# A change to a kernel

A Trainium2 kernel in raw Bass. Each change is traced through the code before it is run; then its result is given, and at the end why.

## The inputs

The reference program's inputs, by name, type and shape:

~~~text
L0_attn_x: float32 [16, 256, 128]
L0_attn_w_qkv: float32 [128, 384]
L0_attn_w_out: float32 [128, 128]
L0_attn_b_out: float32 [128]
L0_attn_proj: float32 [16, 8, 32]
L0_ffn_router_w: float32 [8, 128]
L0_ffn_router_b: float32 [8]
L0_ffn_temperature: float32 [1]
L0_ffn_wg: float32 [8, 128, 256]
L0_ffn_wp: float32 [8, 128, 256]
L0_ffn_wo: float32 [8, 256, 128]
~~~

## The kernel

This version passes the check below. Parts that the changes do not touch are left out, as marked.

~~~python
from contextlib import ExitStack
import concourse.bass as bass
from concourse import mybir
F32 = mybir.dt.float32
I32 = mybir.dt.int32
ALU = mybir.AluOpType
ACT = mybir.ActivationFunctionType
AX_X = mybir.AxisListType.X
P = 128
LN_EPS = 1e-5
DEN_EPS = 1e-6
GATE_EPS = 1e-8
SINKHORN_ITERS = 3
SQRT_TABLE = "sqrt_and_others"
EXP_LN_TABLE = "natural_log_exp_and_others"
F32R = mybir.dt.float32r
def build_program(nc, x, wqT, wkT, wv, w_out, b_out, proj, router_wT, router_b, temperature, w_expert, out):
    D = wv.shape[0]
    NT = x.shape[1] // D
    NB = NT // 2
    HEADS, F = 16, proj.shape[1]
    HD = D // HEADS
    E = router_wT.shape[1]
    FF = w_expert.shape[2] // 3
    FC = FF // P
    FEAT = HEADS * F
    CH = FEAT // P
    HC = HEADS // CH
    VC = HC * HD
    AUG = VC + HC
    TOPK = 2
    ST = 256
    SLOT_TILES = (NT * P * TOPK - E) // ST + E
    GROUP = 4
    NG = NT // GROUP
    RING = 8
    BY_ACT = 2
    ROUTED = 2
    SPLIT = ROUTED + 1
    LOWS = 2 + NB - SPLIT
    LINKS = 8
    EARLY = 8
    slots_x = nc.dram_tensor("slots_x", [SLOT_TILES * ST, D], F32, kind="Internal").ap()
    slots_y = nc.dram_tensor("slots_y", [SLOT_TILES * ST, D], F32, kind="Internal").ap()
    with ExitStack() as ctx:
        def sb(name, shape, dt=F32):
            return ctx.enter_context(nc.sbuf_tensor(name, shape, dt))
        def sem(name):
            return ctx.enter_context(nc.semaphore(name))
        ident = sb("ident", [P, P])
        ones = sb("ones", [P, P])
        earlier = sb("earlier", [P, P])
# ... lines 53 to 63 left out
        wqT_sb, wkT_sb, wv_sb, w_out_sb = (sb(n, [P, D]) for n in ("wqT_sb", "wkT_sb", "wv_sb", "w_out_sb"))
        b_out_sb = sb("b_out_sb", [P, D])
        proj_sb = sb("proj_sb", [P, F])
        proj_diag = sb("proj_diag", [P, HEADS, F])
# ... lines 68 to 70 left out
        router_b_sb = sb("router_b_sb", [P, E])
        temp_sb = sb("temp_sb", [P, 1])
        temp_lim = sb("temp_lim", [P, 1])
        inv_temp = sb("inv_temp", [P, 1])
# ... lines 75 to 91 left out
        W = NT * E
        scores = sb("scores", [P, W])
        row_max, row_sum, row_ln = (sb(n, [P, NT]) for n in ("row_max", "row_sum", "row_ln"))
        row_shift, row_exp, row_log = (sb(n, [P, W]) for n in ("row_shift", "row_exp", "row_log"))
# ... lines 96 to 109 left out
        slot_i = [sb(f"slot_i{k}", [P, NT], I32) for k in range(TOPK)]
        past = sb("past", [P, SLOT_TILES, E])
        expert_f = sb("expert_f", [P, SLOT_TILES])
        expert_i = sb("expert_i", [P, SLOT_TILES], I32)
        w_tile = [sb(f"w_tile{i}", [P, 3 * FF]) for i in range(4)]
        x_tile = [sb(f"x_tile{i}", [P, 2, D]) for i in range(2)]
        xT_tile = [sb(f"xT_tile{i}", [P, ST]) for i in range(2)]
        gate_act = [sb(f"gate_act{i}", [P, FC * ST]) for i in range(2)]
        hidden = [sb(f"hidden{i}", [P, FC, ST]) for i in range(2)]
        y_tile = [sb(f"y_tile{i}", [P, 2, D]) for i in range(2)]
        y_back = sb("y_back", [P, RING, TOPK, D])
        bank = [ctx.enter_context(nc.psum_tensor(f"bank{i}", [P, 512], F32)) for i in range(8)]
        V_BANK, Z_BANK, QT_BANK, KV_BANK, ROUTE_BANK = 0, 1, 5, 6, 7
        ND = CH * AUG
        x_landed = [sem(f"x_landed{g}") for g in range(NG)]
        weights_landed, zeros_landed = sem("weights_landed"), sem("zeros_landed")
        zeros_set, consts_set, ident_set, chunk_mask_set = (
            sem(n) for n in ("zeros_set", "consts_set", "ident_set", "chunk_mask_set"))
        stats_done, moments_done, std_done, rstd_done, shift_done = (
            sem(n) for n in ("stats_done", "moments_done", "std_done", "rstd_done", "shift_done"))
        xn_by_dve, xn_by_act, high_ready, low_ready = (
            sem(n) for n in ("xn_by_dve", "xn_by_act", "high_ready", "low_ready"))
        xnT_ready, xnT_copied, scores_ready, base_added = (
            sem(n) for n in ("xnT_ready", "xnT_copied", "scores_ready", "base_added"))
        diag_ready, w_feat_ready, w_feat_copied = sem("diag_ready"), sem("w_feat_ready"), sem("w_feat_copied")
        xT_staged = [sem(f"xT_staged{i}") for i in range(2)]
        z_ready, z_negmax, z_shifted, feat_ready = (
            sem(n) for n in ("z_ready", "z_negmax", "z_shifted", "feat_ready"))
        v_ready, v_copied, kv_ready, kv_masked = (sem(n) for n in ("v_ready", "v_copied", "kv_ready", "kv_masked"))
        qT_ready, qT_copied, nd_ready, den_step, att_ready = (
            sem(n) for n in ("qT_ready", "qT_copied", "nd_ready", "den_step", "att_ready"))
        attT_ready, attT_copied, proj_ready, acc_added = (
            sem(n) for n in ("attT_ready", "attT_copied", "proj_ready", "acc_added"))
        route_step = sem("route_step")
        row_shifted, row_exped, row_summed, row_lned, row_normed = (
            sem(n) for n in ("row_shifted", "row_exped", "row_summed", "row_lned", "row_normed"))
        cols_in, col_maxed, col_summed, col_lned, col_normed, rows_in = (
            sem(n) for n in ("cols_in", "col_maxed", "col_summed", "col_lned", "col_normed", "rows_in"))
        gates_exped, mask_ready, counts_ready, slots_ready, experts_ready = (
            sem(n) for n in ("gates_exped", "mask_ready", "counts_ready", "slots_ready", "experts_ready"))
        scattered = sem("scattered")
        w_landed = [sem(f"w_landed{i}") for i in range(4)]
        rows_landed = [sem(f"rows_landed{i}") for i in range(2)]
        y_stored = [sem(f"y_stored{i}") for i in range(2)]
        xT_ready, xT_copied, up_ready, relu_done, hidden_ready, y_ready, y_copied = (
            sem(n) for n in ("xT_ready", "xT_copied", "up_ready", "relu_done", "hidden_ready", "y_ready", "y_copied"))
        gathered = [sem(f"gathered{i}") for i in range(RING)]
        row_added = [sem(f"row{k}_added") for k in range(TOPK)]
        out_stored = sem("out_stored")
        N_WEIGHTS = 9
        def routing_tile(j):
            return (j % 2) * NB + j // 2
        def by_tile(t):
            return t[:, :].rearrange("p (i e) -> p i e", e=E)
        def wide(t, n):
            return t[:, :].unsqueeze(2).broadcast_to([P, t.shape[1], n])
        def over_tiles(t, n):
            return t[:, :].unsqueeze(1).broadcast_to([P, n, t.shape[1]])
        def late(v, n):
            return not isinstance(v, int) or v >= n
        def attend_early(engine, step):
            step(-1, -1, 1, back=False, tail=False, route=True)
            step(0, 0, 0, tail=False, route=True)
            for b in range(1, ROUTED):
                step(b, b // 2, b % 2, route=True)
            with engine.Fori(ROUTED // 2, EARLY // 2 - 1) as i:
                step(2 * i, i, 0)
                step(2 * i + 1, i, 1)
            step(EARLY - 2, EARLY // 2 - 1, 0)
            step(EARLY - 1, EARLY // 2 - 1, 1, front=False)
            step(EARLY, EARLY // 2, 0, front=False, back=False)
        def attend_late(step):
            for b in range(EARLY - 1, NB + 1):
                step(b, b // 2, b % 2, front=b + 1 < NB, back=EARLY <= b < NB, tail=b > EARLY)
        def ahead(n, q, r):
            return 4 * q + r + n, q + (r + n) // 4, (r + n) % 4
        def exists(k):
            return not isinstance(k, int) or k < SLOT_TILES
        def experts(engine, step):
            for k in range(4):
                step(k // 4, k % 4)
            last = (SLOT_TILES - 4) // 4
            with engine.Fori(1, last) as q:
                for r in range(4):
                    step(q, r)
            for k in range(4 * last, SLOT_TILES):
                step(k // 4, k % 4)
        block = ctx.enter_context(nc.Block())
        @block.sync
        def _(sp):
# ... lines 200 to 203 left out
            for dst, src in ((wv_sb[:, :], wv), (w_out_sb[:, :], w_out), (b_out_sb[:, :], b_out.broadcast_to([P, D])),
                             (router_b_sb[:, :], router_b.broadcast_to([P, E])),
                             (temp_sb[:, :], temperature.broadcast_to([P, 1]))):
                sp.dma_start(dst, src).then_inc(weights_landed, 16)
            sp.wait_ge(zeros_set, 1)
            ZR = ST * SLOT_TILES // P
            for r in range(0, ZR, 2):
                rows = slots_x.rearrange("(p r) d -> p (r d)", p=P)
                sp.dma_start(rows[:, r * D:(r + 2) * D], zeros[:, :]).then_inc(zeros_landed, 16)
            def stage(f_half, par):
                f = 2 * f_half + par
                sp.wait_ge(z_ready, 4 * (f - 1))
                sp.wait_ge(v_ready, f - 1)
                cols = bass.ds(f * (2 * P), 2 * P)
                sp.dma_start(xT_stage[par][:, :], xnT[:, cols]).then_inc(xT_staged[par], 16)
                sp.dma_start(xT_parts_stage[par][:, :, :].bitcast(F32), xnT_parts[:, :, cols].bitcast(F32))\
                    .then_inc(xT_staged[par], 16)
            sp.wait_ge(xnT_copied, NG)
            sp.wait_ge(low_ready, LOWS)
            with sp.Fori(ROUTED // 2, EARLY // 2 - 1) as i:
# ... lines 224 to 228 left out
            def load_rows(k, q, r):
                if late(k, 2):
                    sp.wait_ge(xT_ready, k - 1)
                sp.dma_start(x_tile[r % 2][:, :, :],
                             xs[bass.ds(k, 1), :, :, :].rearrange("a p t d -> (a p) t d"))\
                    .then_inc(rows_landed[r % 2], 16)
            def load_weights(k, q, r):
                sp.reg_load(expert_reg, expert_i[0:1, bass.ds(k, 1)])
                e = bass.ds(sp.snap(expert_reg, min_val=0, max_val=E - 1), 1)
                if late(k, 4):
                    sp.wait_ge(y_ready, k - 3)
                sp.dma_start(w_tile[r][:, :], w_expert[e, :, :].rearrange("a p n -> (a p) n"))\
                    .then_inc(w_landed[r], 16)
            def store_tile(k, q, r):
                sp.wait_ge(y_copied, k + 1)
                sp.dma_start(ys[bass.ds(k, 1), :, :, :].rearrange("a p t d -> (a p) t d"),
                             y_tile[r % 2][:, :, :]).then_inc(y_stored[r % 2], 16)
            def expert_step(q, r):
                weights, rows = ahead(3, q, r), ahead(4, q, r)
                if exists(weights[0]) and late(weights[0], 4):
                    load_weights(*weights)
                if exists(rows[0]):
                    load_rows(*rows)
                store_tile(*ahead(0, q, r))
# ... lines 253 to 259 left out
            for g in range(NG):
# ... lines 261 to 263 left out
                sp.dma_start(out[:, cols], acc[:, g * GROUP:(g + 1) * GROUP, :].rearrange("p j d -> p (j d)"))\
                    .then_inc(out_stored, 16)
            sp.wait_ge(out_stored, 16 * NG)
        @block.gpsimd
        def _(pool):
            pool.memset(zeros[:, :], 0.0).then_inc(zeros_set, 1)
            pool.memset(ident[:, :], 0.0).then_inc(zeros_set, 1)
            pool.memset(eps_tile[:, :], LN_EPS).then_inc(consts_set, 1)
            pool.memset(ones[:, :], 1.0).then_inc(consts_set, 1)
            pool.memset(head_of_row[:, :], 1.0).then_inc(zeros_set, 1)
            pool.memset(earlier[:, :], 1.0).then_inc(zeros_set, 1)
            pool.memset(scan_keep[:, :, :], 1.0).then_inc(zeros_set, 1)
            for i in range(2):
                pool.memset(v_aug[i][:, :, :, VC:AUG], 1.0).then_inc(consts_set, 1)
            pool.wait_ge(zeros_set, 5)
            pool.affine_select(out=ident[:, :], in_=ident[:, :], compare_op=ALU.not_equal, fill=1.0, base=0,
# ... lines 280 to 282 left out
            pool.affine_select(out=earlier[:, :], in_=earlier[:, :], compare_op=ALU.is_ge, fill=0.0, base=-1,
                               pattern=[[1, P]], channel_multiplier=-1).then_inc(consts_set, 1)
            pool.wait_ge(zeros_set, 6)
            pool.affine_select(out=head_of_row[:, :], in_=head_of_row[:, :], compare_op=ALU.is_ge, fill=0.0,
                               base=HD - 1, pattern=[[HD, HEADS]], channel_multiplier=-1).then_inc(ident_set, 1)
            pool.memset(scan_keep[:, :, 0:1], 0.0).then_inc(consts_set, 1)
            pool.iota(rank_of_expert[:, :], pattern=[[-1, E]], base=E, channel_multiplier=0,
                      allow_small_or_imprecise_dtypes=True).then_inc(consts_set, 1)
            pool.iota(tile_number[:, :, :], pattern=[[1, SLOT_TILES], [0, E]], base=0, channel_multiplier=0,
                      allow_small_or_imprecise_dtypes=True).then_inc(consts_set, 1)
            pool.wait_ge(weights_landed, 16 * N_WEIGHTS)
            for g in range(NG):
                tiles = acc[:, g * GROUP:(g + 1) * GROUP, :]
                pool.wait_ge(xn_by_dve, g + 1)
                pool.wait_ge(xn_by_act, g + 1)
                pool.tensor_tensor(tiles, tiles, xn[:, g * GROUP:(g + 1) * GROUP, :], ALU.add)\
                    .then_inc(base_added, 1)
                pool.wait_ge(base_added, 2 * g + 1)
                pool.tensor_tensor(tiles, tiles, over_tiles(b_out_sb, GROUP), ALU.add).then_inc(base_added, 1)
            for n in range(2):
                pool.wait_ge(high_ready, n + 1)
# ... lines 304 to 312 left out
            pool.wait_ge(slots_ready, TOPK)
            pool.wait_ge(zeros_landed, 16 * (ST * SLOT_TILES // P // 2))
            for j in range(NT):
                i = routing_tile(j)
                for k in range(TOPK):
                    pool.indirect_dma_start(slots_x, bass.IndirectOffsetOnAxis(slot_i[k][:, i:i + 1], 0),
                                            xn[:, j, :], None).then_inc(scattered, 16)
            pool.wait_ge(y_stored[0], 16 * ((SLOT_TILES + 1) // 2))
            pool.wait_ge(y_stored[1], 16 * (SLOT_TILES // 2))
            for j in range(NT):
                i = routing_tile(j)
                if j >= RING:
                    pool.wait_ge(row_added[1], j - RING + 1)
                for k in range(TOPK):
                    pool.indirect_dma_start(y_back[:, j % RING, k, :], None, slots_y,
                                            bass.IndirectOffsetOnAxis(slot_i[k][:, i:i + 1], 0))\
                        .then_inc(gathered[j % RING], 16)
            for r in range(RING):
                pool.wait_ge(gathered[r], 16 * TOPK * (NT // RING))
        CONSTS = 8
        @block.tensor
        def _(pe):
            pe.wait_ge(weights_landed, 16 * N_WEIGHTS)
            pe.wait_ge(diag_ready, 1)
            diag = proj_diag[:, :, :].rearrange("p h f -> p (h f)")
            pe.matmul(bank[2][:, :], wkT_sb[:, :], diag, start=True, stop=True).then_inc(w_feat_ready, 1)
            pe.matmul(bank[3][:, :], wqT_sb[:, :], diag, start=True, stop=True).then_inc(w_feat_ready, 1)
            def transposes(g):
                if g >= 2:
                    pe.wait_ge(xnT_copied, g - 1)
                pe.wait_ge(xn_by_dve, g + 1)
                pe.wait_ge(xn_by_act, g + 1)
                for t in range(GROUP):
                    mm = pe.transpose(bank[g % 2][:, t * P:(t + 1) * P], xn[:, g * GROUP + t, :], ident[:, :])
                mm.then_inc(xnT_ready, 1)
            def router(g):
                pe.wait_ge(xnT_copied, g + 1)
                for t in range(GROUP):
                    j = g * GROUP + t
                    i = routing_tile(j)
                    mm = pe.matmul(bank[ROUTE_BANK][:, i * E:(i + 1) * E], xnT[:, j * P:(j + 1) * P],
                                   router_sb[:, :], start=True, stop=True)
                mm.then_inc(scores_ready, 1)
            pe.wait_ge(ident_set, 1)
            for g in range(NG + 1):
                if g < NG:
                    transposes(g)
                if g >= 1:
                    router(g - 1)
            def xT(f, par, half):
                if isinstance(f, int):
                    return xnT[:, (2 * f + half) * P:(2 * f + half + 1) * P]
                return xT_stage[par][:, half * P:(half + 1) * P]
            def xT_part(f, par, half, part):
                if isinstance(f, int):
                    return xnT_parts[:, part, (2 * f + half) * P:(2 * f + half + 1) * P]
                return xT_parts_stage[par][:, part, half * P:(half + 1) * P]
            def z(n, f, f_half, par):
                if n == 0 and not isinstance(f, int):
                    pe.wait_ge(xT_staged[par], 32 * (f_half + par - ROUTED // 2))
                if late(f, 1):
                    pe.wait_ge(z_shifted, 4 * f + n - 3)
                if not late(f, SPLIT):
                    pe.matmul(bank[Z_BANK + n][:, :], xT(f, par, n % 2), w_feat[:, n // 2, :],
                              start=True, stop=True).then_inc(z_ready, 1)
                    return
                pe.wait_ge(low_ready, LOWS)
                for x_part, w_part in ((0, 0), (0, 1), (1, 0)):
                    mm = pe.matmul(bank[Z_BANK + n][:, :], xT_part(f, par, n % 2, x_part),
                                   w_feat_parts[:, w_part, n // 2, :],
                                   start=(x_part + w_part == 0), stop=(x_part == 1))
                mm.then_inc(z_ready, 1)
            def v(f, par):
                if late(f, 1):
                    pe.wait_ge(v_copied, f)
                for h in range(2):
                    mm = pe.matmul(bank[V_BANK][:, h * P:(h + 1) * P], xT(f, par, h),
                                   wv_sb[:, :], start=True, stop=True)
                mm.then_inc(v_ready, 1)
            def kv(b, par):
                pe.wait_ge(feat_ready, 4 * b + 2)
                pe.wait_ge(v_copied, b + 1)
                if late(b, 1):
                    pe.wait_ge(att_ready, b)
                if isinstance(b, int) and b == EARLY:
                    pe.wait_ge(y_copied, SLOT_TILES)
                for c in range(CH):
                    for h in range(2):
                        mm = pe.matmul(bank[KV_BANK][:, c * AUG:(c + 1) * AUG], feat[par][h][:, c * P:(c + 1) * P],
                                       v_aug[par][:, h, c, :], start=(h == 0), stop=(h == 1))
                mm.then_inc(kv_ready, 1)
            def qT(h, b, par):
                pe.wait_ge(feat_ready, 4 * b + 3 + h)
                if h == 1:
                    pe.wait_ge(qT_copied, 2 * b + 1)
                elif late(b, 2):
                    pe.wait_ge(acc_added, b - 1)
                for c in range(CH):
                    mm = pe.transpose(bank[QT_BANK][:, c * P:(c + 1) * P],
                                      feat[par][2 + h][:, c * P:(c + 1) * P], ident[:, :])
                mm.then_inc(qT_ready, 1)
            def numden(b, par):
                pe.wait_ge(qT_copied, 2 * b + 2)
                pe.wait_ge(kv_masked, b + 1)
                for h in range(2):
                    for c in range(CH):
                        at = ND + (h * CH + c) * AUG
                        mm = pe.matmul(bank[KV_BANK][:, at:at + AUG], qT_sb[h][:, c * P:(c + 1) * P],
                                       kv_sb[par][:, c, :], start=True, stop=True)
                mm.then_inc(nd_ready, 1)
            def attention_T(b):
                pe.wait_ge(att_ready, b + 1)
                for h in range(2):
                    mm = pe.transpose(bank[V_BANK][:, (2 + h) * P:(3 + h) * P], att[:, h * P:(h + 1) * P],
                                      ident[:, :])
                mm.then_inc(attT_ready, 1)
            def project(b, last):
                pe.wait_ge(attT_copied, b + 1)
                if not last:
                    pe.wait_ge(qT_copied, 2 * b + 4)
                for h in range(2):
                    mm = pe.matmul(bank[QT_BANK][:, h * P:(h + 1) * P], attT[:, h * P:(h + 1) * P],
                                   w_out_sb[:, :], start=True, stop=True)
                mm.then_inc(proj_ready, 1)
            def route_link(n):
                part = n % 5
                if n >= 5 * SINKHORN_ITERS:
                    if n == 5 * SINKHORN_ITERS + 1:
                        pe.wait_ge(mask_ready, 1)
                        pe.matmul(bank[ROUTE_BANK][:, 0:W], earlier[:, :], mask[:, :], start=True, stop=True)
                        pe.matmul(bank[ROUTE_BANK][:, W:2 * W], ones[:, :], mask[:, :], start=True, stop=True)\
                            .then_inc(counts_ready, 1)
                elif part == 2:
                    pe.wait_ge(row_normed, n // 5 + 1)
                    for h in range(2):
                        mm = pe.transpose(bank[ROUTE_BANK][:, h * P:(h + 1) * P], row_log[:, h * P:(h + 1) * P],
                                          ident[:, :])
                    mm.then_inc(cols_in, 1)
                elif part == 4:
                    pe.wait_ge(col_normed, n // 5 + 1)
                    for h in range(2):
                        mm = pe.transpose(bank[ROUTE_BANK][:, W + h * P:W + (h + 1) * P],
                                          col_log[:, h * P:(h + 1) * P], ident[:, :])
                    mm.then_inc(rows_in, 1)
            def step(b, b_half, par, front=True, back=True, tail=True, route=False):
                f, f_half, f_par = b + 1, b_half + par, 1 - par
                link = LINKS * f if route else None
                if front:
                    z(0, f, f_half, f_par)
                if route and link >= 1:
                    route_link(link - 1)
                if front:
                    z(1, f, f_half, f_par)
                if route:
                    for n in range(3):
                        route_link(link + n)
                    z(2, f, f_half, f_par)
                if front:
                    v(f, f_par)
                if back:
                    kv(b, par)
                if tail:
                    attention_T(b - 1)
                if back:
                    qT(0, b, par)
                if route:
                    route_link(link + 3)
                    route_link(link + 4)
                    z(3, f, f_half, f_par)
                elif front:
                    z(2, f, f_half, f_par)
                if back:
                    qT(1, b, par)
                if route:
                    route_link(link + 5)
                    route_link(link + 6)
                elif front:
                    z(3, f, f_half, f_par)
                if tail:
                    project(b - 1, last=not back)
                if back:
                    numden(b, par)
            pe.wait_ge(w_feat_copied, 2)
            attend_early(pe, step)
            def rows_T(k, q, r):
                pe.wait_ge(rows_landed[r % 2], 16 * (2 * q + r // 2 + 1))
                if late(k, 2):
                    pe.wait_ge(xT_copied, k - 1)
                for t in range(2):
                    mm = pe.transpose(bank[r % 2][:, t * P:(t + 1) * P], x_tile[r % 2][:, t, :], ident[:, :])
                mm.then_inc(xT_ready, 1)
            def up(k, q, r):
                pe.wait_ge(xT_copied, k + 1)
                pe.wait_ge(w_landed[r], 16 * (q + 1))
                if late(k, 2):
                    pe.wait_ge(hidden_ready, k - 1)
                for half in range(2):
                    for c in range(FC):
                        at = half * FF + c * P
                        mm = pe.matmul(bank[2 + 2 * half + r % 2][:, c * ST:(c + 1) * ST], w_tile[r][:, at:at + P],
                                       xT_tile[r % 2][:, :], start=True, stop=True)
                    mm.then_inc(up_ready, 1)
            def down(k, q, r):
                pe.wait_ge(hidden_ready, k + 1)
                if late(k, 2):
                    pe.wait_ge(y_copied, k - 1)
                for t in range(2):
                    for c in range(FC):
                        at = 2 * FF + c * D
                        mm = pe.matmul(bank[6 + r % 2][:, t * D:(t + 1) * D], hidden[r % 2][:, c, t * P:(t + 1) * P],
                                       w_tile[r][:, at:at + D], start=(c == 0), stop=(c == FC - 1))
                mm.then_inc(y_ready, 1)
            def expert_step(q, r):
                if exists(ahead(2, q, r)[0]):
                    rows_T(*ahead(2, q, r))
                if exists(ahead(1, q, r)[0]):
                    up(*ahead(1, q, r))
                down(*ahead(0, q, r))
            pe.wait_ge(acc_added, EARLY)
            rows_T(0, 0, 0)
            rows_T(1, 0, 1)
            up(0, 0, 0)
            experts(pe, expert_step)
            attend_late(step)
        @block.scalar
        def _(act):
            act.preload_act_table_set(SQRT_TABLE)
            for dst, src in ((router_sb[:, :], router_wT), (proj_sb[:, :], proj), (wkT_sb[:, :], wkT),
                             (wqT_sb[:, :], wqT)):
                act.dma_start(dst, src).then_inc(weights_landed, 16)
            act.wait_ge(consts_set, CONSTS)
            def root(g):
                act.wait_ge(moments_done, g + 1)
                tiles = slice(g * GROUP, (g + 1) * GROUP)
                act.activation(std[:, tiles], moments[:, tiles, 1], ACT.Sqrt, bias=eps_tile[:, :])\
                    .then_inc(std_done, 1)
            def normalise(g):
                act.wait_ge(shift_done, g + 1)
                for j in range((g + 1) * GROUP - BY_ACT, (g + 1) * GROUP):
                    ins = act.activation(xn[:, j, :], acc[:, j, :], ACT.Identity, bias=shift[:, j:j + 1],
                                         scale=rstd[:, j:j + 1])
                ins.then_inc(xn_by_act, 1)
            def copy_xnT(g):
                act.wait_ge(xnT_ready, g + 1)
                act.copy(xnT[:, g * GROUP * P:(g + 1) * GROUP * P], bank[g % 2][:, :]).then_inc(xnT_copied, 1)
            for g in range(NG + 2):
                if g < NG:
                    root(g)
                if 1 <= g <= NG:
                    normalise(g - 1)
                if g >= 2:
                    copy_xnT(g - 2)
                if g == 3:
                    for n in range(2):
                        act.wait_ge(w_feat_ready, n + 1)
                        act.copy(w_feat[:, n, :], bank[2 + n][:, :]).then_inc(w_feat_copied, 1)
            act.preload_act_table_set(EXP_LN_TABLE)
            def features(n, f, par):
                act.wait_ge(z_shifted, 4 * f + n + 1)
                if late(f, 2):
                    if n < 2:
                        act.wait_ge(kv_ready, f - 1)
                    else:
                        act.wait_ge(qT_ready, 2 * f - 4 + n - 1)
                act.activation(feat[par][n][:, :], z_sb[n][:, :], ACT.Exp).then_inc(feat_ready, 1)
            def copy_v(f, par):
                act.wait_ge(v_ready, f + 1)
                if late(f, 2):
                    act.wait_ge(kv_ready, f - 1)
                act.copy(v_aug[par][:, :, :, 0:VC], bank[V_BANK][:, 0:2 * P]
                         .rearrange("p (h c v) -> p h c v", h=2, c=CH)).then_inc(v_copied, 1)
            def copy_qT(h, b):
                act.wait_ge(qT_ready, 2 * b + h + 1)
                if late(b, 1):
                    act.wait_ge(nd_ready, b)
                act.copy(qT_sb[h][:, :], bank[QT_BANK][:, :]).then_inc(qT_copied, 1)
            def copy_attT(b):
                act.wait_ge(attT_ready, b + 1)
                if late(b, 1):
                    act.wait_ge(proj_ready, b)
                act.copy(attT[:, :], bank[V_BANK][:, 2 * P:4 * P]).then_inc(attT_copied, 1)
            def route_link(n):
                it, part = n // 5, n % 5
                if n == 5 * SINKHORN_ITERS:
                    act.wait_ge(rows_in, SINKHORN_ITERS)
                    act.activation(gate_exp[:, :], bank[ROUTE_BANK][:, W:2 * W], ACT.Exp).then_inc(gates_exped, 1)
                elif n < 5 * SINKHORN_ITERS:
                    if part == 0:
                        act.wait_ge(row_shifted, it + 1)
                        act.activation(row_exp[:, :], row_shift[:, :], ACT.Exp).then_inc(row_exped, 1)
                    elif part == 1:
                        act.wait_ge(row_summed, it + 1)
                        act.activation(row_ln[:, :], row_sum[:, :], ACT.Ln).then_inc(row_lned, 1)
                    elif part == 3:
                        act.wait_ge(col_maxed, it + 1)
                        act.activation(col_exp[:, :], bank[ROUTE_BANK][:, 0:W], ACT.Exp, bias=col_negmax[:, :],
                                       accum_out=col_sum[:, :]).then_inc(col_summed, 1)
                        act.wait_ge(col_summed, it + 1)
                        act.activation(col_ln[:, :], col_sum[:, :], ACT.Ln).then_inc(col_lned, 1)
            def step(b, b_half, par, front=True, back=True, tail=True, route=False):
                f, f_par = b + 1, 1 - par
                link = LINKS * f if route else None
                def links(*slots):
                    for n in slots:
                        if route:
                            route_link(link + n)
# ... lines 619 to 642 left out
            def copy_xT(k, q, r):
                act.wait_ge(xT_ready, k + 1)
                if late(k, 2):
                    act.wait_ge(up_ready, 2 * k - 2)
                act.copy(xT_tile[r % 2][:, :], bank[r % 2][:, 0:ST]).then_inc(xT_copied, 1)
            def relu(k, q, r):
                act.wait_ge(up_ready, 2 * k + 1)
                if late(k, 2):
                    act.wait_ge(hidden_ready, k - 1)
                act.activation(gate_act[r % 2][:, :], bank[2 + r % 2][:, :], ACT.Relu).then_inc(relu_done, 1)
            def expert_step(q, r):
                if exists(ahead(2, q, r)[0]):
                    copy_xT(*ahead(2, q, r))
                if exists(ahead(1, q, r)[0]):
                    relu(*ahead(1, q, r))
# ... lines 658 to 663 left out
        def _(dve):
# ... lines 665 to 670 left out
            def statistics(g):
                dve.wait_ge(x_landed[g], 16)
                for t in range(GROUP):
                    ins = dve.bn_stats(stats[:, g * GROUP + t, :], acc[:, g * GROUP + t, :])
                ins.then_inc(stats_done, 1)
                dve.wait_ge(stats_done, g + 1)
                for t in range(GROUP):
                    ins = dve.bn_aggr(moments[:, g * GROUP + t, :], stats[:, g * GROUP + t, :])
                ins.then_inc(moments_done, 1)
            def normalise(g):
                tiles = slice(g * GROUP, (g + 1) * GROUP)
                dve.wait_ge(std_done, g + 1)
                dve.reciprocal(rstd[:, tiles], std[:, tiles]).then_inc(rstd_done, 1)
                dve.wait_ge(rstd_done, g + 1)
                dve.scalar_tensor_tensor(shift[:, tiles], moments[:, tiles, 0], -1.0, rstd[:, tiles],
                                         ALU.mult, ALU.mult).then_inc(shift_done, 1)
                for t in range(GROUP - BY_ACT):
                    j = g * GROUP + t
                    ins = dve.tensor_scalar(xn[:, j, :], acc[:, j, :], moments[:, j, 0:1], rstd[:, j:j + 1],
                                            ALU.subtract, ALU.mult)
                ins.then_inc(xn_by_dve, 1)
            for g in range(NG + 1):
                if g < NG:
                    statistics(g)
                if g >= 1:
                    normalise(g - 1)
                if g == 1:
                    dve.wait_ge(weights_landed, 16 * N_WEIGHTS)
                    dve.wait_ge(ident_set, 2)
                    dve.tensor_tensor(proj_diag[:, :, :], over_tiles(proj_sb, HEADS), wide(head_of_row, F), ALU.mult)\
                        .then_inc(diag_ready, 1)
            def z(n, f, link=None):
                args = bank[Z_BANK + n][:, :].rearrange("p (h f) -> p h f", f=F)
                dve.wait_ge(z_ready, 4 * f + n + 1)
                dve.tensor_reduce(neg_max[n][:, :], args, AX_X, ALU.max, negate=True).then_inc(z_negmax, 1)
                if link is not None:
                    route_link(link + 2 * n)
                dve.wait_ge(z_negmax, 4 * f + n + 1)
                if late(f, 1):
                    dve.wait_ge(feat_ready, 4 * f + n - 3)
                dve.tensor_tensor(z_sb[n][:, :].rearrange("p (h f) -> p h f", f=F), args, wide(neg_max[n], F), ALU.add)\
                    .then_inc(z_shifted, 1)
                if link is not None:
                    route_link(link + 2 * n + 1)
            def mask_kv(b, par):
                dve.wait_ge(kv_ready, b + 1)
                if late(b, 2):
                    dve.wait_ge(nd_ready, b - 1)
                dve.tensor_tensor(kv_sb[par][:, :, :], bank[KV_BANK][:, 0:CH * AUG].rearrange("p (c a) -> p c a", c=CH),
                                  over_tiles(chunk_mask, CH), ALU.mult).then_inc(kv_masked, 1)
            def divide(b):
                nd = bank[KV_BANK][:, ND:ND + 2 * CH * AUG].rearrange("p (c a) -> p c a", a=AUG)
                dve.wait_ge(nd_ready, b + 1)
                dve.tensor_scalar(den[:, :, :], nd[:, :, VC:AUG], DEN_EPS, None, ALU.add).then_inc(den_step, 1)
                dve.wait_ge(den_step, 2 * b + 1)
                dve.reciprocal(inv_den[:, :, :], den[:, :, :]).then_inc(den_step, 1)
# ... lines 727 to 729 left out
                dve.tensor_tensor(att[:, :].rearrange("p (c m d) -> p c m d", c=2 * CH, m=HC),
                                  nd[:, :, 0:VC].rearrange("p c (m d) -> p c m d", m=HC),
                                  inv_den[:, :, :].unsqueeze(3).broadcast_to([P, 2 * CH, HC, HD]), ALU.mult)\
                    .then_inc(att_ready, 1)
            def add_projection(b):
                dve.wait_ge(proj_ready, b + 1)
                if not late(b, 1):
                    dve.wait_ge(base_added, 2 * NG)
                tiles = acc[:, bass.ds(2 * b, 2), :]
                dve.tensor_tensor(tiles, bank[QT_BANK][:, 0:2 * P].rearrange("p (t d) -> p t d", t=2), tiles, ALU.add)\
                    .then_inc(acc_added, 1)
            def combine(g, k):
                if k == 0:
                    dve.wait_ge(acc_added, min((g + 1) * GROUP // 2, EARLY + g - 1))
                for j in range(g * GROUP, (g + 1) * GROUP):
                    if k == 0:
                        dve.wait_ge(gathered[j % RING], 16 * TOPK * (j // RING + 1))
                    else:
                        dve.wait_ge(row_added[0], j + 1)
                    i = routing_tile(j)
                    dve.scalar_tensor_tensor(acc[:, j, :], y_back[:, j % RING, k, :], weight[k][:, i:i + 1],
                                             acc[:, j, :], ALU.mult, ALU.add).then_inc(row_added[k], 1)
            own = [0]
            def settle(ins):
                own[0] += 1
                ins.then_inc(route_step, 1)
                dve.wait_ge(route_step, own[0])
            def choose(k, values):
                settle(dve.tensor_reduce(top[k][:, :], by_tile(values), AX_X, ALU.max))
                settle(dve.tensor_tensor(by_tile(is_best), by_tile(values), wide(top[k], E), ALU.is_equal))
                settle(dve.tensor_tensor(by_tile(ranked), by_tile(is_best), over_tiles(rank_of_expert, NT), ALU.mult))
                settle(dve.tensor_reduce(best_rank[:, :], by_tile(ranked), AX_X, ALU.max))
                settle(dve.tensor_tensor(by_tile(chosen[k]), by_tile(ranked), wide(best_rank, E), ALU.is_equal))
            def route_link(n):
                it, part = n // 5, n % 5
                if n < 5 * SINKHORN_ITERS:
                    if part == 0:
                        if it == 0:
                            src = scores[:, :]
                        else:
                            dve.wait_ge(rows_in, it)
                            src = bank[ROUTE_BANK][:, W:2 * W]
                        src = src.rearrange("p (i e) -> p i e", e=E)
                        settle(dve.tensor_reduce(row_max[:, :], src, AX_X, ALU.max))
                        dve.tensor_tensor(by_tile(row_shift), src, wide(row_max, E), ALU.subtract)\
                            .then_inc(row_shifted, 1)
                    elif part == 1:
                        dve.wait_ge(row_exped, it + 1)
                        dve.tensor_reduce(row_sum[:, :], by_tile(row_exp), AX_X, ALU.add).then_inc(row_summed, 1)
                    elif part == 2:
                        dve.wait_ge(row_lned, it + 1)
                        dve.tensor_tensor(by_tile(row_log), by_tile(row_shift), wide(row_ln, E), ALU.subtract)\
                            .then_inc(row_normed, 1)
                    elif part == 3:
                        dve.wait_ge(cols_in, it + 1)
                        dve.tensor_reduce(col_negmax[:, :], bank[ROUTE_BANK][:, 0:W], AX_X, ALU.max, negate=True)\
                            .then_inc(col_maxed, 1)
                    elif part == 4:
                        dve.wait_ge(col_lned, it + 1)
                        dve.tensor_scalar(col_log[:, :], bank[ROUTE_BANK][:, 0:W], col_negmax[:, :], col_ln[:, :],
                                          ALU.add, ALU.subtract).then_inc(col_normed, 1)
                elif n == 5 * SINKHORN_ITERS:
                    dve.wait_ge(gates_exped, 1)
                    settle(dve.tensor_reduce(gate_sum[:, :], by_tile(gate_exp), AX_X, ALU.add))
                    settle(dve.tensor_scalar(gate_sum[:, :], gate_sum[:, :], GATE_EPS, None, ALU.add))
                    settle(dve.reciprocal(gate_inv[:, :], gate_sum[:, :]))
                    settle(dve.tensor_tensor(by_tile(gates), by_tile(gate_exp), wide(gate_inv, E), ALU.mult))
                    choose(0, gates)
                elif n == 5 * SINKHORN_ITERS + 1:
                    settle(dve.scalar_tensor_tensor(rest[:, :], chosen[0][:, :], -4.0, gates[:, :], ALU.mult, ALU.add))
                    choose(1, rest)
                    dve.tensor_tensor(mask[:, :], chosen[0][:, :], chosen[1][:, :], ALU.add).then_inc(mask_ready, 1)
                elif n == 5 * SINKHORN_ITERS + 2:
                    place()
                elif n == 5 * SINKHORN_ITERS + 3:
                    settle(dve.tensor_tensor(top_sum[:, :], top[0][:, :], top[1][:, :], ALU.add))
                    settle(dve.tensor_scalar(top_sum[:, :], top_sum[:, :], GATE_EPS, None, ALU.add))
                    settle(dve.reciprocal(top_inv[:, :], top_sum[:, :]))
                    for k in range(TOPK):
                        settle(dve.tensor_tensor(weight[k][:, :], top[k][:, :], top_inv[:, :], ALU.mult))
            def place():
# ... lines 811 to 827 left out
                for k in range(TOPK):
                    settle(dve.tensor_tensor(picked[k][:, :], chosen[k][:, :], position[:, :], ALU.mult))
                    settle(dve.tensor_reduce(slot_f[k][:, :], by_tile(picked[k]), AX_X, ALU.add))
                    dve.tensor_copy(slot_i[k][:, :], slot_f[k][:, :]).then_inc(slots_ready, 1)
                settle(dve.tensor_tensor(past[:, :, :], tile_number[:, :, :], over_tiles(tiles_end, SLOT_TILES), ALU.is_ge))
                settle(dve.tensor_reduce(expert_f[:, :], past[:, :, :], AX_X, ALU.add))
                dve.tensor_scalar(expert_i[:, :], expert_f[:, :], float(E - 1), None, ALU.min).then_inc(experts_ready, 1)
            def step(b, b_half, par, front=True, back=True, tail=True, route=False, group=None):
                f = b + 1
                link = LINKS * f if route else None
                if tail:
                    divide(b - 1)
                if front:
                    z(0, f, link)
                    z(1, f, link)
                if back:
                    mask_kv(b, par)
                if group is not None:
                    combine(group, 0)
                if front:
                    z(2, f, link)
                if group is not None:
                    combine(group, 1)
                if front:
                    z(3, f, link)
                if tail:
                    if group is not None:
                        dve.wait_ge(row_added[TOPK - 1], (group + 1) * GROUP)
                    add_projection(b - 1)
            def high(whole, part):
                dve.tensor_copy(part, whole).then_inc(high_ready, 1)
            for n in range(2):
                dve.wait_ge(w_feat_copied, n + 1)
                high(w_feat[:, n, :], w_feat_parts[:, 0, n, :])
            for lo, hi in ((SPLIT * 2 * P, (NG - 1) * GROUP * P), ((NG - 1) * GROUP * P, NT * P)):
                dve.wait_ge(xnT_copied, hi // (GROUP * P))
                high(xnT[:, lo:hi], xnT_parts[:, 0, lo:hi])
            dve.wait_ge(chunk_mask_set, 1 + 2 * HC)
            dve.wait_ge(consts_set, CONSTS)
            settle(dve.tensor_scalar(temp_lim[:, :], temp_sb[:, :], 0.1, None, ALU.max))
            settle(dve.reciprocal(inv_temp[:, :], temp_lim[:, :]))
            dve.wait_ge(scores_ready, NG)
            settle(dve.tensor_tensor(by_tile(scores), bank[ROUTE_BANK][:, 0:W].rearrange("p (i e) -> p i e", e=E),
                                     over_tiles(router_b_sb, NT), ALU.add))
            settle(dve.tensor_scalar(scores[:, :], scores[:, :], inv_temp[:, :], None, ALU.mult))
            attend_early(dve, step)
            def multiply(k, q, r):
                dve.wait_ge(relu_done, k + 1)
                dve.wait_ge(up_ready, 2 * k + 2)
                if late(k, 2):
                    dve.wait_ge(y_ready, k - 1)
                dve.tensor_tensor(hidden[r % 2][:, :, :].rearrange("p c s -> p (c s)"), bank[4 + r % 2][:, :],
                                  gate_act[r % 2][:, :], ALU.mult).then_inc(hidden_ready, 1)
            def copy_y(k, q, r):
                dve.wait_ge(y_ready, k + 1)
                if late(k, 2):
                    dve.wait_ge(y_stored[r % 2], 16 * (2 * q + r // 2))
                dve.tensor_copy(y_tile[r % 2][:, :, :].rearrange("p t d -> p (t d)"), bank[6 + r % 2][:, 0:2 * D])\
                    .then_inc(y_copied, 1)
            def expert_step(q, r):
                if exists(ahead(1, q, r)[0]):
                    multiply(*ahead(1, q, r))
                copy_y(*ahead(0, q, r))
            multiply(0, 0, 0)
            experts(dve, expert_step)
            def late_step(b, b_half, par, front, back, tail):
                group = b - EARLY if EARLY <= b < EARLY + NG else None
                step(b, b_half, par, front=front, back=back, tail=tail, group=group)
            attend_late(late_step)
            for g in range(NB + 1 - EARLY, NG):
                combine(g, 0)
                combine(g, 1)
def kernel(L0_attn_x, L0_attn_w_qkv, L0_attn_w_out, L0_attn_b_out, L0_attn_proj, L0_ffn_router_w, L0_ffn_router_b,
# ... lines 901 to 905 left out
    B, T, D = x.shape
    NT = B * T // P
    w_qkv = np.asarray(L0_attn_w_qkv)
    wg, wp, wo = (np.asarray(a) for a in (L0_ffn_wg, L0_ffn_wp, L0_ffn_wo))
    E, _, FF = wg.shape
# ... lines 911 to 926 left out
    args = [nc.dram_tensor(n, a.shape, mybir.dt.from_np(a.dtype), kind="ExternalInput").ap() for n, a in arrays.items()]
    out = nc.dram_tensor("out_dram", (P, NT * D), F32, kind="ExternalOutput").ap()
# ... lines 929 to 933 left out
~~~

## The check

Each version is built for the chip and then run in the instruction-level simulator with its race detector on. The run must end, and the outputs must be finite and agree with the reference within bounds. A version can fail by a data race, a semaphore race, a deadlock, NaN or inf, wrong values, a read of memory that it has not written, or a refusal by the build. The simulator fills memory that was never written with NaN and refuses most reads of bytes that still belong to an earlier tile. The race detector takes semaphore waits and drains, with what follows from them, as order. Queue order serves between TensorE's matmuls and transposes, except in the row-tile case below; on another engine it does not order a compute instruction's write after an earlier compute instruction's read, whatever the distance. It also counts as data races, when nothing orders them, two engines on one PSUM bank and 32-partition quadrant, reads included; two matmuls from different row tiles of one tiling mode into one bank and quadrant; and two Pool instructions in which different Q7 cores both read or both write the same 16 partitions, the cores being counted from each operand's start partition. A wait on an engine's compute instruction covers its earlier compute instructions. Most reads of SBUF or PSUM bytes last written under another tensor's name are refused, padding included.

## Change 1, to the kernel above

~~~diff
--- before.py
+++ after.py
@@ -122,7 +122,8 @@
         V_BANK, Z_BANK, QT_BANK, KV_BANK, ROUTE_BANK = 0, 1, 5, 6, 7
         ND = CH * AUG
         x_landed = [sem(f"x_landed{g}") for g in range(NG)]
-        weights_landed, zeros_landed = sem("weights_landed"), sem("zeros_landed")
+        feature_weights_landed, weights_landed, zeros_landed = (
+            sem(n) for n in ("feature_weights_landed", "weights_landed", "zeros_landed"))
         zeros_set, consts_set, ident_set, chunk_mask_set = (
             sem(n) for n in ("zeros_set", "consts_set", "ident_set", "chunk_mask_set"))
         stats_done, moments_done, std_done, rstd_done, shift_done = (
@@ -156,7 +157,7 @@
         gathered = [sem(f"gathered{i}") for i in range(RING)]
         row_added = [sem(f"row{k}_added") for k in range(TOPK)]
         out_stored = sem("out_stored")
-        N_WEIGHTS = 9
+        N_FEATURE_WEIGHTS, N_WEIGHTS = 4, 5
         def routing_tile(j):
             return (j % 2) * NB + j // 2
         def by_tile(t):
@@ -332,11 +333,14 @@
         CONSTS = 8
         @block.tensor
         def _(pe):
-            pe.wait_ge(weights_landed, 16 * N_WEIGHTS)
-            pe.wait_ge(diag_ready, 1)
-            diag = proj_diag[:, :, :].rearrange("p h f -> p (h f)")
-            pe.matmul(bank[2][:, :], wkT_sb[:, :], diag, start=True, stop=True).then_inc(w_feat_ready, 1)
-            pe.matmul(bank[3][:, :], wqT_sb[:, :], diag, start=True, stop=True).then_inc(w_feat_ready, 1)
+            def feature_weights():
+                pe.wait_ge(diag_ready, 1)
+                diag = proj_diag[:, :, :].rearrange("p h f -> p (h f)")
+                pe.matmul(bank[2][:, :], wkT_sb[:, :], diag, start=True, stop=True).then_inc(w_feat_ready, 1)
+                pe.matmul(bank[3][:, :], wqT_sb[:, :], diag, start=True, stop=True).then_inc(w_feat_ready, 1)
+            def keep_warm(n):
+                for _ in range(n):
+                    pe.matmul(bank[4][:, 0:P], ones[:, :], ones[:, :], start=True, stop=True)
             def transposes(g):
                 if g >= 2:
                     pe.wait_ge(xnT_copied, g - 1)
@@ -353,12 +357,17 @@
                     mm = pe.matmul(bank[ROUTE_BANK][:, i * E:(i + 1) * E], xnT[:, j * P:(j + 1) * P],
                                    router_sb[:, :], start=True, stop=True)
                 mm.then_inc(scores_ready, 1)
+            pe.wait_ge(consts_set, CONSTS)
+            keep_warm(24)
             pe.wait_ge(ident_set, 1)
-            for g in range(NG + 1):
-                if g < NG:
-                    transposes(g)
+            pe.wait_ge(feature_weights_landed, 16 * N_FEATURE_WEIGHTS)
+            for g in range(NG):
+                transposes(g)
                 if g >= 1:
                     router(g - 1)
+                    keep_warm(2)
+                if g == 1:
+                    feature_weights()
             def xT(f, par, half):
                 if isinstance(f, int):
                     return xnT[:, (2 * f + half) * P:(2 * f + half + 1) * P]
@@ -436,7 +445,9 @@
                 mm.then_inc(proj_ready, 1)
             def route_link(n):
                 part = n % 5
-                if n >= 5 * SINKHORN_ITERS:
+                if n < 0:
+                    router(NG - 1)
+                elif n >= 5 * SINKHORN_ITERS:
                     if n == 5 * SINKHORN_ITERS + 1:
                         pe.wait_ge(mask_ready, 1)
                         pe.matmul(bank[ROUTE_BANK][:, 0:W], earlier[:, :], mask[:, :], start=True, stop=True)
@@ -459,7 +470,7 @@
                 link = LINKS * f if route else None
                 if front:
                     z(0, f, f_half, f_par)
-                if route and link >= 1:
+                if route:
                     route_link(link - 1)
                 if front:
                     z(1, f, f_half, f_par)
@@ -539,7 +550,7 @@
             act.preload_act_table_set(SQRT_TABLE)
             for dst, src in ((router_sb[:, :], router_wT), (proj_sb[:, :], proj), (wkT_sb[:, :], wkT),
                              (wqT_sb[:, :], wqT)):
-                act.dma_start(dst, src).then_inc(weights_landed, 16)
+                act.dma_start(dst, src).then_inc(feature_weights_landed, 16)
             act.wait_ge(consts_set, CONSTS)
             def root(g):
                 act.wait_ge(moments_done, g + 1)
@@ -695,7 +706,7 @@
                 if g >= 1:
                     normalise(g - 1)
                 if g == 1:
-                    dve.wait_ge(weights_landed, 16 * N_WEIGHTS)
+                    dve.wait_ge(feature_weights_landed, 16 * N_FEATURE_WEIGHTS)
                     dve.wait_ge(ident_set, 2)
                     dve.tensor_tensor(proj_diag[:, :, :], over_tiles(proj_sb, HEADS), wide(head_of_row, F), ALU.mult)\
                         .then_inc(diag_ready, 1)
@@ -765,6 +776,11 @@
                 if n < 5 * SINKHORN_ITERS:
                     if part == 0:
                         if it == 0:
+                            dve.wait_ge(scores_ready, NG)
+                            settle(dve.tensor_tensor(
+                                by_tile(scores), bank[ROUTE_BANK][:, 0:W].rearrange("p (i e) -> p i e", e=E),
+                                over_tiles(router_b_sb, NT), ALU.add))
+                            settle(dve.tensor_scalar(scores[:, :], scores[:, :], inv_temp[:, :], None, ALU.mult))
                             src = scores[:, :]
                         else:
                             dve.wait_ge(rows_in, it)
@@ -864,12 +880,9 @@
                 high(xnT[:, lo:hi], xnT_parts[:, 0, lo:hi])
             dve.wait_ge(chunk_mask_set, 1 + 2 * HC)
             dve.wait_ge(consts_set, CONSTS)
+            dve.wait_ge(weights_landed, 16 * N_WEIGHTS)
             settle(dve.tensor_scalar(temp_lim[:, :], temp_sb[:, :], 0.1, None, ALU.max))
             settle(dve.reciprocal(inv_temp[:, :], temp_lim[:, :]))
-            dve.wait_ge(scores_ready, NG)
-            settle(dve.tensor_tensor(by_tile(scores), bank[ROUTE_BANK][:, 0:W].rearrange("p (i e) -> p i e", e=E),
-                                     over_tiles(router_b_sb, NT), ALU.add))
-            settle(dve.tensor_scalar(scores[:, :], scores[:, :], inv_temp[:, :], None, ALU.mult))
             attend_early(dve, step)
             def multiply(k, q, r):
                 dve.wait_ge(relu_done, k + 1)
~~~

### Trace

**Step 1. Hunks in order.**
- Semaphores: `feature_weights_landed` is added.
- Constants: `N_WEIGHTS = 9` becomes `N_FEATURE_WEIGHTS, N_WEIGHTS = 4, 5`.
- PE head: the wait on `weights_landed` goes. The two matmuls into `bank[2]` and `bank[3]` move into `feature_weights()`. `keep_warm(n)` writes `bank[4][:, 0:P]` from `ones`.
- PE loop: new waits on `consts_set` and `feature_weights_landed`. The loop shrinks to `range(NG)`, so `router(NG - 1)` leaves it. `feature_weights()` runs at g = 1.
- PE `route_link`: n < 0 runs `router(NG - 1)`.
- PE `step`: `if route:` replaces `if route and link >= 1:`, between z(0) and z(1).
- ACT: its four loads increment the new semaphore.
- DVE: the wait before `proj_diag` uses the new semaphore. The `scores` computation moves into `route_link(0)`. A wait on `weights_landed` precedes `temp_lim`.

**Step 2. Sizes.** The transposes of `row_log` cover W = 2·P = 256 columns. With the bank layout this fits NT = 32 and E = 8, so NG = 8, NB = 16 and SLOT_TILES = 39. What follows needs only that NG is even, so that group NG−1 uses `bank[1]`.

**Step 3. Semaphore counts.** ACT issues four loads, giving 64 = 16·4. SP's printed loop issues five to `weights_landed`, giving 80 = 16·5. The old total of nine matches 4 + 5. Pool's wait is `16 * N_WEIGHTS` = 80, which covers `b_out_sb`, an SP load. Each wait asks for the full total of its semaphore, so no partial sum can satisfy it.

**Step 4. Who now orders each weight on PE?** `router_sb`, `wkT_sb` and `wqT_sb` are ACT loads, and PE waits for 64 before the loop. `proj_sb` is read by DVE after its own wait for 64. `wv_sb` and `w_out_sb` have lost PE's direct wait. Does v(0) read `wv_sb` too early? In step(-1), PE runs `route_link(link + n)` for n = 0, 1, 2 before `v`. Link 2 has `pe.wait_ge(row_normed, n // 5 + 1)`, that is 1. DVE increments `row_normed` only after `dve.wait_ge(weights_landed, 16 * N_WEIGHTS)`. The order follows through DVE, and `w_out_sb` is read later still. `router_b_sb` and `temp_sb` are read by DVE after that same wait.

**Step 5. `keep_warm`.** `ones` is written by Pool. The printed `consts_set` increments are eps, ones, two `v_aug`, `earlier`, `scan_keep` and two iotas, which makes 8 = CONSTS, so the wait needs all of them. `bank[4]` is Z_BANK + 3. Its first reader on another engine is DVE's z(3), which waits `z_ready` 4 and so follows PE's z(3), which itself follows every warm-up matmul in PE order. The operands are fp32 with 128 rows and an output of 128 columns, inside one bank.

**Step 6. Can the moved feature weights block?** At g = 1 PE runs transposes(1), router(0), keep_warm(2) and then waits `diag_ready`. router(0) needs `xnT_copied` 1, which ACT gives at its g = 2 after normalise(1). That needs `shift_done` 2 from DVE at g = 2, and nothing there depends on the feature matmuls. DVE's diag at g = 1 needs only loads and `ident_set`. ACT at g = 3 runs copy_xnT(1), then waits `w_feat_ready` 1 and 2, both reachable. There is no cycle.

**Step 7. Scores on DVE.** In step(-1), DVE z(0) waits `z_ready` 1, reduces, then `route_link(0)` waits `scores_ready` 8. PE issues z(0) and then router(7), which brings 8. Neither waits on a later DVE action. In ROUTE_BANK, router(7) is PE's last write before DVE's read. The next PE write there waits `row_normed` 1, after DVE's read.

**Step 8. The removed trip g = NG.** The old last trip ran router(7), whose first line is `pe.wait_ge(xnT_copied, g + 1)`, that is 8, before anything in `step`. What did this wait also protect? ACT's copy_xnT(7) reads `bank[g % 2]` = `bank[1]`, and z(0) writes `bank[Z_BANK + 0]` = `bank[1]`.

The new PE sequence at the end of the loop:
- g = 7: `transposes(7)` waits `xnT_copied` 6, writes all of `bank[1]` and increments `xnT_ready` to 8.
- `router(6)` waits `xnT_copied` 7, so copy_xnT(6) of `bank[0]` is finished.
- `keep_warm(2)` writes `bank[4]`.
- `pe.wait_ge(w_feat_copied, 2)`.
- step(-1, -1, 1): f = 0, `z(0, 0, 0, 0)`.

Inside that z, f is an int, so there is no `xT_staged` wait. `late(0, 1)` is false, so there is no `z_shifted` wait. `not late(0, SPLIT)` is true, so the matmul into `bank[1][:, :]` issues at once. Only afterwards does `route_link(-1)` reach router(7) and its wait for 8.

**Step 9. Does another wait imply copy_xnT(7)?** `w_feat_copied` 2 comes from ACT's g = 3 trip, right after copy_xnT(1). copy_xnT(7) belongs to ACT's trip g = 9, later in ACT's order. The highest `xnT_copied` value PE has seen is 7. `xn_by_act` 8 comes from normalise(7) in ACT's trip g = 8, before copy_xnT(7). DVE does wait for 8 before `high`, but PE has waited on nothing after that point. So the ACT read of `bank[1]`, all four quadrants, and the z(0) write are unordered. ACT waits only for `xnT_ready` 8, which precedes z(0) in PE's order. The Trainium skill's PSUM page makes two engines on one bank and quadrant a collision, and here the bytes are also the same. If z(0) goes first, the last 512 columns of `xnT` hold z values.

**Step 10. Remaining banks.** v(0) writes `bank[0]`, last read by copy_xnT(6), covered by `xnT_copied` 7. z(1) and z(2) write banks 2 and 3, covered by `w_feat_copied` 2, and they follow router(7) anyway. The router reads of `xnT` keep their own wait. Only `bank[1]` is exposed.

**Step 11. Weighing.** The missing order exists on every schedule, since no chain of semaphores joins copy_xnT(7) to z(0). It is met at the first step, before any wrong value could reach an output. No deadlock or illegal operand was found. The left-out lines cannot add a wait between the printed PE lines. The forecast is a data race on `bank[1]`, between the PE matmul of z(0) and the ACT copy of group 7.

Verdict before the run: it fails with a data race (chance of passing: 4 in 100).

### Result

The version failed with a data race.

~~~text
PsumBankConflict: PSUM bank conflict (core 0): Activation READ(bank1) and the earlier PE WRITE(bank1) both use PSUM bank 1, partitions 0-31, and nothing orders them: the earlier instruction is PE instruction #101 and engine Activation is only synchronized with PE instructions through #94.
Prior Instruction I-1076 :  PE Matmult wait:S[w_feat_copied]>=2 out=[dt.float32@bank1_set:[[512, 128], [1, 512]]] in=[dt.float32@w_feat_set:[[1024, 128], [1, 512]], dt.float32@xnT_set:[[4096, 128], [1, 128]]] start_tensor_calc=True stop_tensor_calc=True tile_size=(128, 128) tile_position=(0, 0)  update:S[z_ready]++1
Current Instruction I-2364 : ACT TensorCopy wait:S[xnT_ready]>=8 out=[dt.float32@xnT_set+3584:[[4096, 128], [1, 512]]] in=[dt.float32@bank1_set:[[512, 128], [1, 512]]]  update:S[xnT_copied]++1
~~~

## Trying a fix

Steps 8 and 9 found it. I-1076 is z(0)'s matmul into `bank1`, I-2364 is copy_xnT(7). ACT knows PE through #94, the last transpose of group 7; four `router(6)` and two `keep_warm(2)` matmuls follow as #95 to #100, and z(0) is #101.

~~~diff
--- before.py
+++ after.py
@@ -505,4 +505,5 @@
                     numden(b, par)
             pe.wait_ge(w_feat_copied, 2)
+            pe.wait_ge(xnT_copied, NG)
             attend_early(pe, step)
             def rows_T(k, q, r):
~~~

PE now waits for `xnT_copied` 8 before z(0), so copy_xnT(7) has read `bank[1]` before it is overwritten. That copy needs only `xnT_ready` 8, issued earlier by PE, and ACT's preceding work, so no cycle arises. `router(NG - 1)` stays in `route_link`. What remains is a fault hidden by the first, in the new load semaphore or the moved scores; the printed counts and orders for both hold. Chance of passing: 92 in 100.

The patched version passed the check.

The run confirms that the wait closes the race and that the message hid no second fault; the patched version was not run on a chip. The patch cures the fault. The overlap of z(0) with `copy_xnT(7)` that it removes is the fault itself, so no sound overlap is given up. `router(NG - 1)` stays behind z(0), where its own wait for 8 is now already met.

## Why change 1 failed

The rule is that of the check and of the Trainium skill's PSUM page: two engines on one bank and quadrant need an order.

Before the change, `router(7)` ran in the trip g = 8, and its wait on `xnT_copied` stood ahead of `attend_early`, so it also protected bank 1 from z(0).

A chip could be harmed too (not run): that page has the bank unarbitrated, with error 1004 and wrong data on a collision, and an earlier z(0) replaces transposed inputs with z values.

The trace in hindsight. The deciding steps were 8 and 9, and both hold. Recounted: `xnT_set+3584` is 7·512 and the row of 4096 is 32·128, so NT = 32 and NG = 8, and with W = 256 E is 8, as step 2 took them; SLOT_TILES is 8184 // 256 + 8 = 39. The patched version passes with the same split of weight semaphores, the same `keep_warm` and the moved scores, which supports steps 3 to 7 under the checker. Step 11's claim that left-out lines add no PE wait rests on the printed PE block being unbroken there.

To carry over. When a loop's last trip is moved past later work, list the waits inside that trip and check which buffers or PSUM banks they protected besides the moved call's own operands, here the bank that the next matmul reuses.
